# A change to a kernel

A Trainium2 kernel in raw Bass. Each change is traced through the code before it is run; then its result is given, and at the end why.

## The inputs

From the reference program:

~~~python
kernel_name = 'mk_xattn_seq_d1_seqx_r4_1eb0af'
~~~

The reference program's inputs, by name, type and shape:

~~~text
x: float32 [16, 128, 320]
ctx_768: float32 [16, 128, 192]
L0_xattn_Wq: float32 [320, 320]
L0_xattn_Wk: float32 [192, 320]
L0_xattn_Wv: float32 [192, 320]
L0_xattn_Wq_ca: float32 [4, 320]
L0_xattn_Wk_ca: float32 [192, 320]
L0_xattn_Wv_ca: float32 [192, 320]
L0_xattn_Wout: float32 [320, 320]
L0_xattn_b_out: float32 [320]
~~~

## The kernel

This version passes the check below. Parts that the changes do not touch are left out, as marked.

~~~python
from contextlib import ExitStack
import concourse.bass as bass
from concourse import mybir
F32 = mybir.dt.float32
F32R = mybir.dt.float32r
BF16 = mybir.dt.bfloat16
U32 = mybir.dt.uint32
ACT = mybir.ActivationFunctionType
ALU = mybir.AluOpType
AX = mybir.AxisListType
B, S, HID = 16, 128, 320
CAD, T = 192, 4
HEADS = 8
D = HID // HEADS
SCALE = float(D) ** -0.5
KEYS = S - T
PAIRS = B // 2
KC = 3 * D
NC = 3
# ... lines 20 to 26 left out
CP = 2
# ... lines 28 to 30 left out
KL = QW - QC
HALF = 64
TAIL_ROWS = HID - QC
# ... lines 34 to 39 left out
BIAS_ROW = 96
X_SPLIT = 1 + XC
CTX_SPLIT = 1 + CP
P3_PART = [0, 0, 1, 1]
VW_PART = [0, 1, 0, 1]
class At:
    def __init__(self, j, a, b, kind):
        self.j, self.a, self.b, self.kind = j, a, b, kind
        self.par = b % 2
    def lin(self, per, off=0):
        if self.a == 0:
            return per * self.b + off
        return self.j * (per * self.a) + (per * self.b + off)
    def half(self, per, off=0):
        if self.a == 0:
            return per * (self.b // 2) + off
        return self.j * per + (per * (self.b // 2) + off)
    def next(self):
        return At(self.j, self.a, self.b + 1, "next")
class Ring:
    def __init__(self, prologue, first, mid, last, epilogue):
        self.lists = dict(prologue=prologue, first=first, mid=mid, last=last, epilogue=epilogue)
    def no(self, at, name):
        n = {k: len(v) for k, v in self.lists.items()}
        if at == "prologue":
            k = self.lists["prologue"].index(name)
            return k, k % 2
        if at == "epilogue":
            k = n["prologue"] + n["first"] + (PAIRS - 2) * n["mid"] + n["last"]
            k += self.lists["epilogue"].index(name)
            return k, k % 2
        k = self.lists[at.kind].index(name)
        if at.kind == "first":
            k += n["prologue"]
            return k, k % 2
        k += n["prologue"] + n["first"] - n["mid"]
        return at.lin(n["mid"], k), (n["mid"] * at.b + k) % 2
# ... lines 77 to 86 left out
def of_d(late, end, front):
    return (end * ["hsT0"] + ["PV0"] + late * LATE_D[0] + end * ["out0"]
            + front * ["KT2"] + late * LATE_D[1] + end * ["out1"] + ["PV1"]
            + front * ["KT01"] + late * LATE_D[2] + front * ["MsT"] + ["PV2"]
            + late * LATE_D[3] + ["PV3"])
RING_A = Ring(["QM", "MT", "k2T", "QT01", "G0", "V0", "G2", "V1", "XG"],
              of_a(0, 1), of_a(1, 1), of_a(1, 0), ["P3T"])
RING_D = Ring(["CA0", "MsT", "G1", "KT2", "KT01"],
              of_d(1, 0, 1), of_d(0, 1, 1), of_d(0, 1, 0), ["out0", "out1"])
def attention(nc, x, x_cols, x_heads, ctx_cols, ca_cols, ca_picked, Wq, WqT, Wk, Wv, Wq_ca, Wk_ca,
              Wv_ca, Wout, Wout_heads, masks_in, out):
    with ExitStack() as stack:
# ... lines 99 to 102 left out
        def sem(name):
            return stack.enter_context(nc.semaphore(name))
# ... lines 105 to 119 left out
        masks = sb("masks", [128, 2, NC, HEADS, T])
# ... lines 121 to 126 left out
        ca_rows = sb("ca_rows", [128, B, S], BF16)
        ca_now = sb("ca_now", [128, 2, 4, S], BF16)
# ... lines 129 to 144 left out
        k_rows = sb("k_rows", [KC, 2, 2, KEYS])
        k_tail = sb("k_tail", [TAIL_ROWS, 2, 2, KEYS])
        k_moved = sb("k_moved", [HALF + D, 3, 2, KEYS])
        k_tail_moved = sb("k_tail_moved", [HALF + D, 2, 2, KEYS])
# ... lines 149 to 152 left out
        m_stack = sb("m_stack", [S, 2, HEADS, 32], BF16)
        m_rows = sb("m_rows", [128, 2, 2, S], BF16)
        neg_max = sb("neg_max", [S, HEADS])
        max_rest = sb("max_rest", [S, HEADS])
        probs = sb("probs", [S, HEADS, S])
        sums = sb("sums", [S, 2, HEADS])
        recip = sb("recip", [S, 2, HEADS])
        probsT = sb("probsT", [S, HEADS, S])
        hs = sb("hs", [S, 2, XC * XP])
        xg = sb("xg", [S, 2, HEADS, XW])
        by_tile = sb("by_tile", [S, 2, 2 * S])
        hsT_r = [sb(f"hsT_r{i}", [XP, 2, XC, S], F32R) for i in range(2)]
        by_head = sb("by_head", [S, 2, HEADS, HD])
        scores3 = sb("scores3", [S, 2, HT])
        max3 = sb("max3", [S, 2 * HEADS])
        less3 = sb("less3", [S, 2 * HEADS, T])
        exp3 = sb("exp3", [S, 2 * HEADS, T])
        sum3 = sb("sum3", [S, 2, 2 * HEADS])
# ... lines 171 to 175 left out
        turned = [ps("turned0"), ps("turned1")]
# ... lines 177 to 202 left out
        ctx_split = sem("ctx_split")
        x_split = sem("x_split")
        hs_twice = sem("hs_twice")
# ... lines 206 to 215 left out
        d_filled = sem("d_filled")
        d_drained = sem("d_drained")
        scored = sem("scored")
        maxed = sem("maxed")
        max_split = sem("max_split")
        stack_turned = sem("stack_turned")
        placed = sem("placed")
# ... lines 223 to 228 stand in the diff
        inverted = sem("inverted")
        scores3_made = sem("scores3_made")
        max3_made = sem("max3_made")
        less3_made = sem("less3_made")
        exp3_made = sem("exp3_made")
        sum3_made = sem("sum3_made")
# ... lines 235 to 247 left out
        def pairs(engine, body):
            body(At(0, 0, 0, "first"))
            with engine.Fori(0, (PAIRS - 2) // 2) as j:
                body(At(j, 2, 1, "mid"))
                body(At(j, 2, 2, "mid"))
            body(At(0, 0, PAIRS - 1, "last"))
        def unit(at, k):
            return at.lin(4, k)
        @block.sync
        def _(sp):
            def load_x(row, par):
                sp.dma_start(x_sb[:, par], x[bass.ds(row, 2)].rearrange("b s h -> s b h")) \
                    .then_inc(loaded_x[par], 16)
            def load_xT(pair):
                sp.dma_start(xT[:].rearrange("p c n -> p (c n)"),
                             x_cols[bass.ds(pair, 1)].rearrange("o p n -> (o p) n")) \
                    .then_inc(loaded_xT, 16)
            def load_ctx(pair):
                sp.dma_start(ctxT[:].rearrange("p c n -> p (c n)"),
                             ctx_cols[bass.ds(pair, 1)].rearrange("o p n -> (o p) n")) \
                    .then_inc(loaded_ctx, 16)
            def load_xh(pair):
                sp.dma_start(x_h[:].rearrange("p c n -> p (c n)"),
                             x_heads[bass.ds(pair, 1)].rearrange("o p n -> (o p) n")) \
                    .then_inc(loaded_xh, 16)
            def store(b, row):
                sp.dma_start(out[bass.ds(row, 1)].rearrange("b s h -> (b s) h"), out_sb[:, b, :]) \
# ... lines 275 to 290 left out
            sp.wait_ge(ctx_split, CTX_SPLIT)
            load_ctx(1)
            sp.wait_ge(a_filled, RING_A.no("prologue", "XG")[0] + 1)
# ... lines 294 to 296 left out
            def move_k_tail(filled, par):
                sp.wait_ge(d_drained, filled)
                sp.dma_start(k_tail_moved[HALF:HALF + D, par], k_tail[D:2 * D, par]) \
                    .then_inc(k_tail_in_place, 16)
            def move_k(filled):
                sp.wait_ge(d_drained, filled)
# ... lines 303 to 316 left out
            move_q_tail(RING_A.no("prologue", "QM")[0] + 1, 0)
            move_q(RING_A.no("prologue", "QT01")[0] + 1, 0)
            move_k_tail(RING_D.no("prologue", "KT2")[0] + 1, 0)
            move_k(RING_D.no("prologue", "KT01")[0] + 1)
            def body(at):
                more, ahead = at.kind != "last", at.a != 0 or at.b + 2 < PAIRS
                first, par = at.kind == "first", 1 - at.par
                if more:
                    tail_out = fixed(RING_D.no(at, "KT2")[0] + 1)
                    keys_out = fixed(RING_D.no(at, "KT01")[0] + 1)
                    q_tail_out = fixed(RING_A.no(at, "QM")[0] + 1)
                    q_out = fixed(RING_A.no(at, "QT01")[0] + 1)
                if not first:
                    before = [fixed(at.lin(2, b - 2)) for b in range(2)]
                    out_made = [fixed(RING_D.no(at, f"out{b}")[0] + 1) for b in range(2)]
                    if more:
                        row = fixed(at.lin(2, 2))
                if more and ahead:
                    pair = fixed(at.lin(1, 2))
                    x_done = fixed(at.lin(X_SPLIT, 2 * X_SPLIT))
                    ctx_done = fixed(at.lin(CTX_SPLIT, 2 * CTX_SPLIT))
                    xg_made = fixed(RING_A.no(at, "XG")[0] + 1)
                if not first:
                    sp.wait_ge(d_drained, out_made[0])
                    store(0, before[0])
                if more:
                    move_k_tail(tail_out, par)
                if not first:
                    sp.wait_ge(d_drained, out_made[1])
                    store(1, before[1])
                    if more:
                        load_x(row, par)
                if more and ahead:
                    sp.wait_ge(x_split, x_done)
                    load_xT(pair)
                    sp.wait_ge(ctx_split, ctx_done)
                    load_ctx(pair)
                if more:
                    move_q_tail(q_tail_out, par)
                    move_k(keys_out)
                if more and ahead:
                    sp.wait_ge(a_filled, xg_made)
                    load_xh(pair)
                if more:
                    move_q(q_out, par)
            body(At(0, 0, 0, "first"))
            sp.wait_ge(d_drained, RING_D.no(At(0, 0, 0, "first"), "VW3")[0] + 1)
# ... lines 364 to 369 left out
            with sp.Fori(0, (PAIRS - 2) // 2 - 1) as j:
                body(At(j, 2, 1, "mid"))
                body(At(j, 2, 2, "mid"))
            body(At(0, 0, PAIRS - 3, "mid"))
            body(At(0, 0, PAIRS - 2, "mid"))
            body(At(0, 0, PAIRS - 1, "last"))
            for b in range(2):
                sp.wait_ge(d_drained, RING_D.no("epilogue", f"out{b}")[0] + 1)
# ... lines 378 to 381 left out
        def _(pool):
            gp = nc.gpsimd
            gp.memset(ident[:], 0.0).then_inc(made, 1)
            pool.wait_ge(made, 1)
            gp.affine_select(out=ident[:], in_=ident[:], compare_op=ALU.not_equal, fill=1.0, base=0,
                             pattern=[[-1, 128]], channel_multiplier=1).then_inc(made, 1)
            pool.wait_ge(made, 2)
            gp.tensor_copy(ident16[:], ident[:]).then_inc(made, 1)
            gp.memset(m_stack[:, :, :, MAX_COL:], 0.0).then_inc(made, 1)
            pool.wait_ge(made, 4)
            gp.memset(m_stack[:, :, 0:4, MAX_COL:MAX_COL + 3], 1.0).then_inc(made, 1)
            gp.memset(m_stack[:, :, 4:8, MAX_COL + 3:MAX_COL + 6], 1.0).then_inc(made, 1)
            gp.memset(zeros[:], 0.0).then_inc(zeroed, 1)
            gp.memset(xg[:, :, :, HD:HD + 1], 1.0)
            gp.memset(xg[:, :, :, HD + 1:], 0.0).then_inc(made, 1)
            pool.wait_ge(loaded_caT, 16)
            by_token = caT[:].rearrange("c r (b t) -> c r b t", t=T)
            for r in range(2):
                gp.tensor_tensor(ca_diff[:, r].rearrange("c (b t) -> c b t", t=TD),
# ... lines 401 to 403 left out
            for b in range(2):
                gp.memset(out_sb[:, b, 0:2], 0.0).then_inc(out_free[b], 16)
            def split(src, rest, parts, base, done):
                gp.tensor_tensor(parts[:, 0, :], src, zeros[:, 0:2 * HT], ALU.add).then_inc(done, 1)
                pool.wait_ge(done, base + 1)
                gp.tensor_tensor(rest[:, :], src, parts[:, 0, :], ALU.subtract).then_inc(done, 1)
                pool.wait_ge(done, base + 2)
                gp.tensor_tensor(parts[:, 1, :], rest[:, :], zeros[:, 0:2 * HT], ALU.add) \
                    .then_inc(done, 1)
                pool.wait_ge(done, base + 3)
            def low_inputs(at):
                for src, parts, per, done in ((xT, xT_r, X_SPLIT, x_split),
                                              (ctxT, ctxT_r, CTX_SPLIT, ctx_split)):
                    pool.wait_ge(done, at.lin(per, per + 1))
                    for c in range(per - 1):
                        gp.tensor_tensor(parts[1][:, c, :], src[:, c, :], parts[0][:, c, :],
                                         ALU.subtract).then_inc(done, 1)
            def stack_m(at):
                base = at.lin(9, 9)
                pool.wait_ge(a_drained, RING_A.no(at, "MT")[0] + 1)
                split(m[:, :], m_rest, m_parts, base, m_step)
                for slot, part in sorted(enumerate(M_PART), key=lambda sp: -sp[1]):
# ... lines 426 to 428 left out
                    if part == 2:
                        less = m_parts[:, 1, :].rearrange("k (bh t) -> k bh t", t=T)
                        gp.tensor_tensor(dst, src, less, ALU.subtract).then_inc(m_step, 1)
                    else:
                        gp.tensor_copy(dst, src).then_inc(m_step, 1)
            def low_weight(w, parts, full, n):
                pool.wait_ge(w_high, n)
                gp.tensor_tensor(parts[:, full + 1:], w[:, 0:full], parts[:, 0:full], ALU.subtract) \
                    .then_inc(w_parts, 1)
                pool.wait_ge(w_parts, 2 * n - 1)
                gp.tensor_tensor(parts[64:XP, full], w[64:XP, full], parts[64:XP, full],
                                 ALU.subtract).then_inc(w_parts, 1)
                pool.wait_ge(w_parts, 2 * n)
# ... lines 442 to 447 stand in the diff
            def body(at):
                if at.kind != "last":
                    low_inputs(at)
                if at.kind != "first":
# ... lines 452 to 457 stand in the diff
                if at.kind == "last":
                    pool.wait_ge(d_drained, RING_D.no(at, "PV3")[0] + 1)
                    twice(1)
            pairs(pool, body)
        @block.scalar
        def _(act):
            def copy(dst, src, scale=1.0):
                return nc.scalar.activation(dst, src, ACT.Copy, scale=scale)
            def piece(at, name):
                n, bank = RING_A.no(at, name)
# ... lines 468 to 475 left out
            copy(xT_r[0][:], xT[:]).then_inc(x_split, 1)
            act.wait_ge(loaded_ctx, 16)
            copy(ctxT_r[0][:], ctxT[:]).then_inc(ctx_split, 1)
            def high_weight(w, parts, full):
                copy(parts[:, 0:full + 1], w[:]).then_inc(w_high, 1)
            act.wait_ge(loaded_wk, 16)
            high_weight(wk, wk_r, CP - 1)
            def setup(name):
# ... lines 484 to 491 left out
                else:
                    ins = g_out(copy, src, int(name[1]))
                ins.then_inc(a_drained, 1)
            def front(at, name):
                par = 0 if at == "prologue" else 1 - at.par
                src = piece(at, name)
                if name == "MT":
                    ins = copy(m[:, :].rearrange("k (b n) -> k b n", b=2),
                               src[:, 0:2 * KL].rearrange("k (b n) -> k b n", b=2)[:, :, HID - QC:KL])
                elif name == "XG":
                    ins = copy(xg[:, :, :, 0:HD], src[:, 0:2 * HEADS * HD]
                               .rearrange("k (b h n) -> k b h n", b=2, h=HEADS))
                elif name == "QT01":
                    ins = copy(qT[:, par, 0:2, :], src[0:KC, :].rearrange("p (c n) -> p c n", c=2),
                               SCALE)
                elif name == "QM":
                    ins = copy(qT[0:KL, par, 2, :], src[0:KL, 0:2 * S], SCALE)
                ins.then_inc(a_drained, 1)
            def values(src, par, b):
                copy(v_sb[0:KEYS, par, b, :], src[0:KEYS, 0:HID]).then_inc(a_drained, 1)
# ... lines 512 to 515 left out
            def high_x(at):
                act.wait_ge(a_filled, RING_A.ago(at, "QT01")[0] + 1)
                act.wait_ge(loaded_xT, at.lin(16, 32))
                copy(xT_r[0][:], xT[:]).then_inc(x_split, 1)
            def high_ctx(at):
                act.wait_ge(a_filled, RING_A.ago(at, "V1")[0] + 1)
                act.wait_ge(loaded_ctx, at.lin(16, 32))
                copy(ctxT_r[0][:], ctxT[:]).then_inc(ctx_split, 1)
            def high_hidden(at, b):
                if b == 0:
                    n, bank = RING_D.no(at, "hsT0")
                    act.wait_ge(d_filled, n + 1)
# ... lines 528 to 531 left out
                copy(hsT_r[0][:, b], src[:, 0:XC * S].rearrange("p (c n) -> p c n", c=XC)) \
                    .then_inc(hs_high, 1)
            def exps_turned(n):
                for half in range(2):
                    act.wait_ge(turned_full, n * 2 + (half + 1))
                    nc.scalar.activation(probsT[:, 4 * half:4 * half + 4, :],
                                         turned[half].rearrange("k (h q) -> k h q", h=4), ACT.Exp) \
                        .then_inc(exped, 1)
# ... lines 540 to 548 left out
            front("prologue", "QM")
            act.wait_ge(loaded_wv, 16)
            high_weight(wv, wv_r, CP - 1)
            front("prologue", "MT")
            setup("k2T")
            front("prologue", "QT01")
# ... lines 555 to 558 left out
            front("prologue", "XG")
# ... lines 560 to 562 left out
                act.wait_ge(less3_made, at.lin(1, 1))
                nc.scalar.activation(exp3[:], less3[:], ACT.Exp, scale=SCALE).then_inc(exp3_made, 1)
            def copy_probs3(at):
                src = piece(at, "P3T")
                copy(probs3T[:, :, :], src[:, 0:2 * S].rearrange("p (b n) -> p b n", b=2)) \
                    .then_inc(a_drained, 1)
            def copy_tiles(at, k):
# ... lines 570 to 575 stand in the diff
                    high_x(at)
# ... lines 577 to 591 stand in the diff
                if more:
                    front(at, "QM")
                    front(at, "MT")
# ... lines 595 to 600 stand in the diff
                    front(at, "QT01")
            pairs(act, body)
            for b in range(2):
                act.wait_ge(last_turned, b + 1)
                copy(hsT_r[0][:, b], scores[b][:, 0:XC * S].rearrange("p (c n) -> p c n", c=XC)) \
                    .then_inc(hs_high, 1)
            copy_probs3("epilogue")
        @block.vector
        def _(dve):
            v = nc.vector
            def copy(dst, src):
                return v.tensor_copy(dst, src)
            def piece(at, name):
                n, bank = RING_D.no(at, name)
                dve.wait_ge(d_filled, n + 1)
# ... lines 616 to 620 left out
            v.memset(ca_now[:].bitcast(U32), 0)
# ... lines 622 to 624 left out
            v.tensor_tensor(wq[:, :, HID:QW].rearrange("p c (h t) -> p c h t", h=HEADS),
                            wca_t[:].unsqueeze(2).broadcast_to([XP, XC, HEADS, T]),
# ... lines 627 to 629 left out
            copy(wq_r[:, 0:XC], wq[:]).then_inc(wq_split, 1)
# ... lines 631 to 650 left out
                            .broadcast_to([S, B, 4, T])
                            for t in (ca_parts[:, 0, :], ca_parts[:, 1, :], ca_rest[:, :])]
                    if part == 2:
                        v.tensor_tensor(dst, wide[2], wide[1], ALU.subtract).then_inc(ca_split, 1)
                    else:
                        v.tensor_copy(dst, wide[part]).then_inc(ca_split, 1)
# ... lines 657 to 666 stand in the diff
                    if name == "v2T":
                        for c in range(NC):
                            rows = KC if c < NC - 1 else BIAS_ROW
                            ins = v.tensor_tensor(
                                v2_blocks[0:rows, c].rearrange("p b (h t) -> p b h t", h=HEADS),
                                src[0:rows, c * B * T:(c + 1) * B * T]
                                    .rearrange("p (b t) -> p b t", b=B)
                                    .unsqueeze(2).broadcast_to([rows, B, HEADS, T]),
                                hmask[0:rows, c].unsqueeze(1).broadcast_to([rows, B, HEADS, T]),
                                ALU.mult)
                    elif name == "CA1":
                        ins = ca_rows_out(src, 1)
                    else:
                        n = int(name[2])
                        copy(vw_parts[0][:, n, :], src[:, 0:HID]).then_inc(vw_high, 1)
# ... lines 682 to 684 left out
                    ins.then_inc(d_drained, 1)
            def front(at, name):
                par = 0 if at == "prologue" else 1 - at.par
                src = piece(at, name)
                if name == "KT01":
                    ins = copy(k_rows[:].rearrange("p c b k -> p (c b k)"), src[0:KC, 0:4 * KEYS])
                elif name == "KT2":
                    ins = copy(k_tail[:, par].rearrange("p b k -> p (b k)"),
                               src[0:TAIL_ROWS, 0:2 * KEYS])
                else:
                    ins = copy(m_rows[:, :, :, :],
                               src[:, 0:2 * S].bitcast(BF16)
                                   .rearrange("p (b g n) -> p b g n", b=2, g=2))
                ins.then_inc(d_drained, 1)
            def maxima(n, keys):
                for half in range(2):
                    dve.wait_ge(scored, n * 2 + (half + 1))
# ... lines 702 to 704 left out
            def split_max(at, b):
                done, base = at.lin(8, 4 * b), at.lin(2, b)
                part = ca_stack[:, bass.ds(base, 1), :, MAX_COL:MAX_COL + 6] \
# ... lines 708 to 711 left out
                copy(part[:, :, :, :, 0], whole).then_inc(max_split, 1)
# ... lines 713 to 716 left out
                copy(part[:, :, :, :, 1], rest).then_inc(max_split, 1)
# ... lines 718 to 720 left out
            def place(at, b):
                dve.wait_ge(stack_turned, at.lin(2, b + 1))
                src = scores[0].bitcast(BF16)
                for j in range(4):
                    rows = slice(32 * j, 32 * j + 32)
                    last = copy(ca_less[rows, j, :], src[rows, 0:S])
                last.then_inc(placed, 1)
            def turned_copy(n, keys):
                for half in range(2):
                    dve.wait_ge(turned_full, n * 2 + (half + 1))
                    copy(probsT[0:keys, 4 * half:4 * half + 4, :],
                         turned[half][0:keys, :].rearrange("k (h q) -> k h q", h=4)) \
                        .then_inc(turned_out, 1)
            def norm(at, k):
                n = unit(at, k)
                if k < 2:
                    src = piece(at, f"PV{k}")[:, 2 * S:4 * S] \
                        .rearrange("q (h n) -> q h n", h=HEADS)
                    v.reciprocal(recip[:, k, :], src[:, :, HD]).then_inc(inverted, 1)
                    dve.wait_ge(inverted, n + 1)
                    v.tensor_tensor(by_head[:, k], src[:, :, 0:HD],
                                    recip[:, k, :].unsqueeze(2).broadcast_to([S, HEADS, HD]),
                                    ALU.mult).then_inc(d_drained, 1)
# ... lines 744 to 748 left out
                v.tensor_tensor(hs[:, k - 2, 0:HID].rearrange("q (h d) -> q h d", h=HEADS),
                                src[:, 0:HID].rearrange("q (h d) -> q h d", h=HEADS),
                                recip[:, k % 2, :].unsqueeze(2).broadcast_to([S, HEADS, D]),
                                ALU.mult).then_inc(d_drained, 1)
            def over_heads(at, k):
                dve.wait_ge(d_drained, RING_D.no(at, f"PV{k}")[0] + 1)
# ... lines 755 to 757 left out
            def softmax3_start(at):
# ... lines 759 to 762 left out
                v.tensor_tensor(less3[:], src,
                                max3[:].unsqueeze(2).broadcast_to([S, 2 * HEADS, T]),
                                ALU.subtract).then_inc(less3_made, 1)
            def softmax3_end(at):
                dve.wait_ge(exp3_made, at.lin(1, 1))
                v.tensor_reduce(sum3[:, 0, :], exp3[:], AX.X, ALU.add).then_inc(sum3_made, 1)
                dve.wait_ge(sum3_made, at.lin(1, 1))
                v.reciprocal(sum3[:, 1, :], sum3[:, 0, :]).then_inc(inv3_made, 1)
                dve.wait_ge(inv3_made, at.lin(1, 1))
                v.tensor_tensor(p3[:].rearrange("q b (h t) -> q (b h) t", t=T), exp3[:],
                                sum3[:, 1, :].unsqueeze(2).broadcast_to([S, 2 * HEADS, T]),
                                ALU.mult).then_inc(probs3_made, 1)
                dve.wait_ge(probs3_made, at.lin(3, 1))
                wide = p3[:].unsqueeze(2).broadcast_to([S, 2, 2, HT])
                copy(probs3[:, :, 0:2, :], wide).then_inc(probs3_made, 1)
                dve.wait_ge(probs3_made, at.lin(3, 2))
                v.tensor_tensor(probs3[:, :, 2:4, :], wide, probs3[:, :, 0:2, :],
                                ALU.subtract).then_inc(probs3_made, 1)
            def low_hidden(at, b):
                src = piece(at, "hsT0") if b == 0 else scores[1]
                dve.wait_ge(hs_high, at.lin(2, b - 1))
                v.tensor_tensor(hsT_r[1][:, b], src[:, 0:XC * S].rearrange("p (c n) -> p c n", c=XC),
                                hsT_r[0][:, b], ALU.subtract) \
                    .then_inc(d_drained if b == 0 else hidden_low, 1)
# ... lines 787 to 791 left out
            def finish(at, b, par):
                src = piece(at, f"out{b}")
                if at == "epilogue":
# ... lines 795 to 799 left out
                v.tensor_tensor(out_sb[:, b, :], src[:, 0:HID], x_sb[:, par, b, :], ALU.add) \
                    .then_inc(d_drained, 1)
            def low_ctx():
                dve.wait_ge(ctx_split, 1)
                v.tensor_tensor(ctxT_r[1][:], ctxT[:], ctxT_r[0][:], ALU.subtract) \
                    .then_inc(ctx_split, CP)
            def stack_m():
                dve.wait_ge(a_drained, RING_A.no("prologue", "MT")[0] + 1)
                copy(m_parts[:, 0, :], m[:, :]).then_inc(m_step, 1)
# ... lines 809 to 812 left out
                copy(m_parts[:, 1, :], m_rest[:, :]).then_inc(m_step, 1)
# ... lines 814 to 816 left out
                for slot, part in enumerate(M_PART):
                    dst = m_stack[:, :, :, T * slot:T * slot + T].rearrange("k b h t -> k (b h) t")
                    if part == 2:
                        v.tensor_tensor(dst, wide[2], wide[1], ALU.subtract).then_inc(m_step, 1)
                    else:
                        copy(dst, wide[part]).then_inc(m_step, 1)
            dve.wait_ge(loaded_ca, 16)
# ... lines 824 to 830 stand in the diff
            maxima(0, S)
            split_max(At(0, 0, 0, "first"), 0)
            g_out(lambda o, i, mask: v.tensor_scalar(o, i, mask, None, ALU.mult),
                  piece("prologue", "G1"), 1).then_inc(d_drained, 1)
            front("prologue", "KT2")
            place(At(0, 0, 0, "first"), 0)
            front("prologue", "KT01")
            def body(at):
                more, first = at.kind != "last", at.kind == "first"
                maxima(unit(at, 1), S)
# ... lines 841 to 843 left out
                if more:
# ... lines 845 to 848 left out
                if not more:
# ... lines 850 to 855 left out
                if more:
                    front(at, "KT2")
                maxima(unit(at, 2), KEYS)
# ... lines 859 to 862 left out
                if more:
# ... lines 864 to 866 left out
                turned_copy(unit(at, 2), KEYS)
                maxima(unit(at, 3), KEYS)
                if not more:
                    norm(at, 1)
                    over_heads(at, 1)
                    softmax3_start(at)
                if more:
                    front(at, "KT01")
# ... lines 875 to 885 stand in the diff
                if first:
                    late(at, 3)
                if more:
                    place(at.next(), 0)
# ... lines 890 to 897 stand in the diff
            finish("epilogue", 1, (PAIRS - 1) % 2)
        @block.tensor
        def _(pe):
            mm = nc.tensor.matmul
            def fill_a(at, name):
                n, bank = RING_A.no(at, name)
# ... lines 904 to 906 left out
            def fill_d(at, name):
                n, bank = RING_D.no(at, name)
                if not (isinstance(n, int) and n < 2):
                    pe.wait_ge(d_drained, n - 1)
                return bank_d[bank]
            def got_a(at, name):
                pe.wait_ge(a_drained, RING_A.no(at, name)[0] + 1)
            def got_d(at, name):
                pe.wait_ge(d_drained, RING_D.no(at, name)[0] + 1)
            def turn(dst, src, rows, eye=None):
                return nc.tensor.transpose(dst, src, (ident if eye is None else eye)[0:rows, 0:rows])
# ... lines 918 to 922 left out
            def setup(name):
# ... lines 924 to 927 left out
                else:
# ... lines 929 to 931 left out
                    for c in range(NC):
                        rows, heads = (KC, 3) if c < 2 else (HID - 2 * KC, 2)
                        width = B * heads * TD
                        last = mm(dst[0:KC, c * B * 3 * TD:c * B * 3 * TD + width],
                                  wqT[0:rows, c, r * KC:(r + 1) * KC],
                                  k2_blocks[0:rows, c, :, 0:heads * TD], start=True, stop=True)
                last.then_inc(d_filled if name == "G1" else a_filled, 1)
# ... lines 939 to 948 left out
            def late(at, step):
                for name in LATE_D[step]:
# ... lines 951 to 953 left out
                    elif name[:2] == "VW":
# ... lines 955 to 958 left out
                        for c in range(NC):
                            rows = KC if c < NC - 1 else BIAS_ROW + 1
                            last = mm(dst[:, 0:HID],
                                      v2_blocks[0:rows, c, 4 * n:4 * n + 4, :]
                                          .rearrange("p b n -> p (b n)"),
                                      wout_heads[0:rows, c, :], start=c == 0, stop=c == NC - 1)
                    else:
                        last = turn_ca(dst, 1)
                    last.then_inc(d_filled, 1)
# ... lines 968 to 972 left out
            def front(at, name):
# ... lines 974 to 977 left out
                if name in ("QM", "QT01"):
                    if name == "QM":
                        pe.wait_ge(x_split, split(X_SPLIT))
                    for i, q in enumerate((2,) if name == "QM" else (0, 1)):
                        rows = KL if q == 2 else KC
                        last = passes(dst[0:rows, i * 2 * S:(i + 1) * 2 * S], X_PASSES,
                                      lambda w, half, c: wq_r[:, w, Q_CHUNKS[q]],
                                      lambda w, half, c: xT_r[half][:, c, :])
                elif name == "XG":
                    row = 0 if at == "prologue" else at.lin(2, 2)
                    pe.wait_ge(loaded_xh, split(16))
                    for b in range(2):
                        for r in range(NC):
                            heads = 3 if r < 2 else 2
                            last = mm(dst[:, (HEADS * b + 3 * r) * HD:(HEADS * b + 3 * r + heads) * HD],
                                      x_h[:, r, b * S:(b + 1) * S],
                                      g_blocks[:, r, bass.ds(row + b, 1), 0:heads, :]
                                          .rearrange("p b j n -> p (b j n)"),
                                      start=True, stop=True)
                elif name == "MT":
# ... lines 998 to 1001 left out
                elif name in ("KT01", "KT2"):
                    if name == "KT2":
                        pe.wait_ge(ctx_split, split(CTX_SPLIT))
                    for i, k in enumerate((0, 1) if name == "KT01" else (2,)):
                        rows = TAIL_ROWS if k == 2 else KC
                        last = passes(dst[0:rows, i * 2 * KEYS:(i + 1) * 2 * KEYS], C_PASSES,
                                      lambda w, half, c: wk_r[:, w, KC * k:KC * k + rows],
                                      lambda w, half, c: ctxT_r[half][:, c, :]
                                      .rearrange("p (b k) -> p b k", b=2)[:, :, 0:KEYS])
                elif name in ("V0", "V1"):
                    b = int(name[1])
                    last = passes(dst[0:KEYS, 0:HID], C_PASSES,
                                  lambda w, half, c: ctxT_r[half][:, c, b * S:b * S + KEYS],
# ... lines 1015 to 1023 left out
                last.then_inc(a_filled if a else d_filled, 1)
            def channel_scores(n, at, b):
                for half in range(2):
                    for k in range(4):
                        last = mm(scores[half][:, k * S:(k + 1) * S],
                                  ca_now[:, b, k, :], m_rows[:, b, half, :],
                                  start=True, stop=True)
                    last.then_inc(scored, 1)
            def turn_stack(at, b):
                pe.wait_ge(max_split, at.lin(8, 4 * b + 4))
                turn(scores[0].bitcast(BF16)[:, 0:S],
                     ca_stack[:, bass.ds(at.lin(2, b), 1)].rearrange("q o j n -> q (o j n)"),
                     S, ident16).then_inc(stack_turned, 1)
            def scores_turned(at, b):
                pe.wait_ge(placed, at.lin(2, b + 1))
                for half in range(2):
                    mm(turned[half][:, :], m_rows[:, b, half, :],
                       ca_less[:, :, :].rearrange("p j q -> p (j q)"), start=True, stop=True) \
                        .then_inc(turned_full, 1)
            def token_scores(at, b):
                tok = slice(b * S, (b + 1) * S)
                low, high = slice(0, D), slice(HALF, HALF + D)
# ... lines 1046 to 1051 left out
                for k in range(4):
                    for half, qs, ks in ((0, q_low, k_low), (1, q_high, k_high)):
                        ins = mm(scores[half][:, k * KEYS:(k + 1) * KEYS], qs[k], ks[k],
                                 start=True, stop=True)
                        if k == 3:
                            ins.then_inc(scored, 1)
            def turn_probs(n, keys):
                for half in range(2):
                    pe.wait_ge(exped, n * 2 + (half + 1))
                    for k in range(4):
                        last = turn(turned[half][0:keys, k * S:(k + 1) * S],
                                    probs[:, 4 * half + k, 0:keys], S)
                    last.then_inc(turned_full, 1)
            def weigh_tiles(at, k):
                n = unit(at, k)
                dst = fill_d(at, f"PV{k}")
                for half in range(2):
                    pe.wait_ge(exped, n * 2 + (half + 1))
                    for j in range(4):
                        last = mm(dst[XW * j:XW * j + XW, half * S:(half + 1) * S],
                                  xg[:, k, 4 * half + j, :], probsT[:, 4 * half + j, :],
                                  start=True, stop=True)
                last.then_inc(tiles_weighed, 1)
            def turn_tiles(at, k):
                pe.wait_ge(tiles_out, at.lin(2, k + 1))
                dst = bank_d[RING_D.no(at, f"PV{k}")[1]]
                for half in range(2):
                    last = turn(dst[:, (2 + half) * S:(3 + half) * S],
                                by_tile[:, k, half * S:(half + 1) * S], S)
                last.then_inc(d_filled, 1)
            def weigh(at, k):
                b, keys = k % 2, KEYS
                dst = fill_d(at, f"PV{k}")
                for h in range(HEADS):
                    if h % 4 == 0:
                        pe.wait_ge(turned_out, at.lin(4, 2 * b + (h // 4 + 1)))
# ... lines 1088 to 1095 stand in the diff
                    last = turn(dst[:, c * S:(c + 1) * S], hs[:, b, c * XP:(c + 1) * XP], S)
                return last
            def turn_hidden(at, b):
                if b == 0:
                    dst, done = fill_d(at, "hsT0"), d_filled
                else:
                    pe.wait_ge(maxed, at.lin(8, 4))
                    dst, done = scores[1], hidden_turned
                pe.wait_ge(hs_twice, at.lin(2, b - 1))
                turn_chunks(dst, b).then_inc(done, 1)
            def turn_last(b):
                pe.wait_ge(hs_twice, 2 * (PAIRS - 1) + b + 1)
                turn_chunks(scores[b], b).then_inc(last_turned, 1)
            def turn_probs3(at):
                dst = fill_a(at, "P3T")
                pe.wait_ge(probs3_made, 3 * PAIRS if at == "epilogue" else at.lin(3))
                for b in range(2):
                    last = turn(dst[:, b * S:(b + 1) * S],
                                probs3[:, b].rearrange("q j n -> q (j n)").bitcast(F32), S)
                last.then_inc(a_filled, 1)
            def add_probs3(at, b, dst, **group):
                got_a(at, "P3T")
                pe.wait_ge(vw_stacked, 16 * 16)
                seq = B - 2 + b if at == "epilogue" else at.lin(2, b - 2)
                return mm(dst[:, 0:HID], probs3T[:, b, :],
                          vw_stack[:, bass.ds(seq, 1), :].rearrange("p g n -> p (g n)"), **group)
            def add_hidden(at, b, dst, first, last):
                if at == "epilogue":
                    pe.wait_ge(last_low, b + 1)
                elif b == 0:
                    got_d(at, "hsT0")
                else:
                    pe.wait_ge(hidden_low, at.lin(1))
                pe.wait_ge(w_parts, 6)
# ... lines 1130 to 1144 stand in the diff
            pe.wait_ge(ca_split, 4 + len(CA_PART))
            dst = fill_d("prologue", "CA0")
            turn_ca(dst, 0).then_inc(d_filled, 1)
            front("prologue", "MT")
            setup("k2T")
            front("prologue", "QT01")
            pe.wait_ge(made, 6)
            front("prologue", "MsT")
            setup("G0")
            got_d("prologue", "MsT")
            channel_scores(0, At(0, 0, 0, "first"), 0)
            setup("G1")
            pe.wait_ge(w_parts, 4)
            front("prologue", "V0")
            front("prologue", "KT2")
            turn_stack(At(0, 0, 0, "first"), 0)
            setup("G2")
            front("prologue", "V1")
            front("prologue", "KT01")
            got_a("prologue", "G2")
            got_d("prologue", "G1")
            front("prologue", "XG")
            def body(at):
                more, first = at.kind != "last", at.kind == "first"
                scores_turned(at, 0)
# ... lines 1170 to 1176 stand in the diff
                if first:
                    turn_tiles(at, 0)
                    late(at, 0)
# ... lines 1180 to 1185 stand in the diff
                    front(at, "KT2")
                scores_turned(at, 1)
                pe.wait_ge(q_in_place, at.lin(64, 64))
                pe.wait_ge(k_in_place, at.lin(48, 48))
                if not first:
                    pe.wait_ge(hidden_low, at.lin(1))
                token_scores(at, 0)
                if first:
                    late(at, 1)
                else:
                    project(at, 1)
                weigh_tiles(at, 1)
                if more:
# ... lines 1199 to 1223 stand in the diff
                weigh(at, 3)
            pairs(pe, body)
            dst = fill_d("epilogue", "out0")
            add_hidden("epilogue", 0, dst, True, False)
            turn_last(1)
            turn_probs3("epilogue")
            add_probs3("epilogue", 0, dst, start=False, stop=True).then_inc(d_filled, 1)
            dst = fill_d("epilogue", "out1")
            add_probs3("epilogue", 1, dst, start=True, stop=False)
            add_hidden("epilogue", 1, dst, False, True).then_inc(d_filled, 1)
def kernel(**inputs):
# ... lines 1235 to 1239 left out
    def by_chunks(a, chunks, rows):
        full = np.zeros((chunks * rows,) + a.shape[1:], a.dtype)
        full[:a.shape[0]] = a
        return full.reshape(chunks, rows, *a.shape[1:]).swapaxes(0, 1)
# ... lines 1244 to 1255 left out
    ca = ctx[:, KEYS:].reshape(B * T, CAD).T
    picked = np.linspace(0, CAD - 1, S).astype(np.int64)
    heads_out = by_chunks(w["Wout"], NC, KC).copy()
    heads_out[BIAS_ROW, NC - 1] = w["b_out"]
    own = np.zeros((HID, HEADS, T), np.float32)
    for h in range(HEADS):
        own[h * D:(h + 1) * D, h] = 1.0
    masks = np.zeros((128, 2, NC, HEADS, T), np.float32)
    masks[:, 0] = twice(own)
    masks[0:KC, 1] = by_chunks(own, NC, KC)
    sent = {
# ... lines 1267 to 1271 left out
        "ca_picked": ca[picked],
# ... lines 1273 to 1284 left out
    for name, a in sent.items():
        a = np.ascontiguousarray(a)
        arrays[f"in_{name}"] = a
        args.append(nc.dram_tensor(f"in_{name}", a.shape, mb.dt.from_np(a.dtype), kind="ExternalInput").ap())
    args.append(nc.dram_tensor("out_0", (B, S, HID), mb.dt.float32, kind="ExternalOutput").ap())
# ... lines 1290 to 1292 left out
~~~

## The check

Each version is built for the chip and then run in the instruction-level simulator with its race detector on. The run must end, and the outputs must be finite and agree with the reference within bounds. A version can fail by a data race, a semaphore race, a deadlock, NaN or inf, wrong values, a read of memory that it has not written, or a refusal by the build. The simulator fills memory that was never written with NaN and refuses most reads of bytes that still belong to an earlier tile.

## Change 1, to the kernel above

~~~diff
--- before.py
+++ after.py
@@ -223,6 +223,7 @@
         exped = sem("exped")
         turned_full = sem("turned_full")
         turned_out = sem("turned_out")
+        picked = sem("picked")
         ca_diff_made = sem("ca_diff_made")
         tiles_weighed = sem("tiles_weighed")
         tiles_out = sem("tiles_out")
@@ -442,6 +443,18 @@
             low_weight(wk, wk_r, CP - 1, 1)
             low_weight(wv, wv_r, CP - 1, 2)
             low_weight(wout, wout_r, XC - 1, 3)
+            def pick_ca(at):
+                pool.wait_ge(scored, at.lin(8, 4))
+                pool.wait_ge(ctx_split, at.lin(CTX_SPLIT, 2 * CTX_SPLIT))
+                if at.kind != "first":
+                    pool.wait_ge(hs_twice, at.lin(2))
+                if at.kind != "first":
+                    pool.wait_ge(d_drained, RING_D.no(At(0, 0, 0, "first"), "CA1")[0] + 1)
+                for j in range(4):
+                    rows = slice(32 * j, 32 * j + 32)
+                    gp.tensor_copy(ca_now[rows, :, j, :],
+                                   ca_rows[rows, bass.ds(at.lin(2, 2), 2), :]).then_inc(picked, 1)
+                    pool.wait_ge(picked, at.lin(4, j + 1))
             def twice(b):
                 gp.tensor_tensor(hs[:, b, HID:], hs[:, b, HID - 64:HID], zeros[:, 0:64], ALU.add) \
                     .then_inc(hs_twice, 1)
@@ -452,6 +465,7 @@
                     pool.wait_ge(d_drained, RING_D.ago(at, "PV3")[0] + 1)
                     twice(1)
                 if at.kind != "last":
+                    pick_ca(at)
                     stack_m(at)
                 pool.wait_ge(d_drained, RING_D.no(at, "PV2")[0] + 1)
                 twice(0)
@@ -570,6 +584,12 @@
                 n, bank = RING_D.no(at, f"PV{k}")
                 act.wait_ge(tiles_weighed, at.lin(2, k + 1))
                 copy(by_tile[:, k, :], bank_d[bank][:, 0:2 * S]).then_inc(tiles_out, 1)
+            def copy_turned(n):
+                for half in range(2):
+                    act.wait_ge(turned_full, n * 2 + (half + 1))
+                    copy(probsT[0:KEYS, 4 * half:4 * half + 4, :],
+                         turned[half][0:KEYS, :].rearrange("k (h q) -> k h q", h=4)) \
+                        .then_inc(turned_out, 1)
             def body(at):
                 more, first = at.kind != "last", at.kind == "first"
                 if more:
@@ -577,15 +597,15 @@
                 if not first:
                     values_before(at, 0)
                     values_before(at, 1)
+                exps_turned(unit(at, 0))
                 if more:
                     high_ctx(at)
-                exps_turned(unit(at, 0))
                 if not first:
                     high_hidden(at, 0)
-                    copy_probs3(at)
                 copy_tiles(at, 0)
                 if not first:
                     high_hidden(at, 1)
+                    copy_probs3(at)
                 exps_turned(unit(at, 1))
                 exps(unit(at, 2), 0, KEYS)
                 copy_tiles(at, 1)
@@ -595,6 +615,7 @@
                     front(at, "XG")
                     exps3(at)
                 exps(unit(at, 3), 1, KEYS)
+                copy_turned(unit(at, 3))
                 if not more:
                     exps3(at)
                 if more:
@@ -657,10 +678,6 @@
             def ca_rows_out(src, n):
                 return copy(ca_rows[:, 8 * n:8 * n + 8, :],
                             src.bitcast(BF16).rearrange("p (b q) -> p b q", b=8))
-            def pick_ca(row):
-                for j in range(4):
-                    rows = slice(32 * j, 32 * j + 32)
-                    copy(ca_now[rows, :, j, :], ca_rows[rows, bass.ds(row, 2), :])
             def late(at, step):
                 for name in LATE_D[step]:
                     src = piece(at, name)
@@ -824,7 +841,9 @@
             stack_ca()
             ca_rows_out(piece("prologue", "CA0"), 0).then_inc(d_drained, 1)
             dve.wait_ge(d_drained, RING_D.no("prologue", "CA0")[0] + 1)
-            pick_ca(0)
+            for j in range(4):
+                rows = slice(32 * j, 32 * j + 32)
+                copy(ca_now[rows, :, j, :], ca_rows[rows, 0:2, :])
             stack_m()
             low_ctx()
             front("prologue", "MsT")
@@ -875,11 +894,8 @@
                 if first:
                     late(at, 2)
                 if more:
-                    softmax3_end(at)
-                    pick_ca(at.lin(2, 2))
                     front(at, "MsT")
                 norm(at, 2)
-                turned_copy(unit(at, 3), KEYS)
                 if more:
                     maxima(unit(at, 4), S)
                     split_max(at.next(), 0)
@@ -890,8 +906,7 @@
                 else:
                     last_hidden(0)
                 norm(at, 3)
-                if not more:
-                    softmax3_end(at)
+                softmax3_end(at)
             pairs(dve, body)
             last_hidden(1)
             finish("epilogue", 0, (PAIRS - 1) % 2)
@@ -1088,8 +1103,6 @@
                     v_at = HEAD_ORDER[h] * D
                     last = mm(dst[:, h * D:(h + 1) * D], probsT[0:keys, h, :],
                               v_sb[0:keys, at.par, b, v_at:v_at + D], start=True, stop=True)
-                    if k == 3 and h == HEADS - 2 and at.kind != "last":
-                        turn_stack(at.next(), 0)
                 last.then_inc(d_filled, 1)
             def turn_chunks(dst, b):
                 for c in range(XC):
@@ -1130,15 +1143,18 @@
                 for i, (w, half, c) in enumerate(X_PASSES):
                     ins = mm(dst[:, 0:HID], hsT_r[half][:, b, c, :], wout_r[:, w, :],
                              start=first and i == 0, stop=last and i == len(X_PASSES) - 1)
-                    if b == 0 and i == 2 and at != "epilogue":
+                    if b == 0 and i == 3 and at != "epilogue":
+                        turn_tiles(at, 0)
                         turn_stack(at, 1)
                 return ins
             def project(at, b):
                 dst = fill_d(at, f"out{b}")
-                add_probs3(at, b, dst, start=True, stop=False)
                 if b == 0:
-                    turn_tiles(at, 0)
-                add_hidden(at, b, dst, False, True).then_inc(d_filled, 1)
+                    add_hidden(at, b, dst, True, False)
+                    add_probs3(at, b, dst, start=False, stop=True).then_inc(d_filled, 1)
+                else:
+                    add_probs3(at, b, dst, start=True, stop=False)
+                    add_hidden(at, b, dst, False, True).then_inc(d_filled, 1)
             pe.wait_ge(made, 3)
             pe.wait_ge(wq_split, 4)
             front("prologue", "QM")
@@ -1170,7 +1186,6 @@
                 channel_scores(unit(at, 1), at, 1)
                 if not first:
                     turn_hidden(at, 0)
-                    turn_probs3(at)
                 if first:
                     pe.wait_ge(made, 7)
                 weigh_tiles(at, 0)
@@ -1180,6 +1195,7 @@
                     turn_stack(at, 1)
                 else:
                     turn_hidden(at, 1)
+                    turn_probs3(at)
                     project(at, 0)
                 pe.wait_ge(k_tail_in_place, at.lin(16, 16))
                 if more:
@@ -1199,25 +1215,27 @@
                     front(at, "QM")
                 turn_tiles(at, 1)
                 turn_probs(unit(at, 2), KEYS)
+                if more:
+                    front(at, "MT")
                 token_scores(at, 1)
-                if more:
-                    front(at, "MT")
                 if more:
                     front(at, "KT01")
                     front(at, "XG")
                 if first:
                     late(at, 2)
                 if more:
-                    front(at, "QT01")
                     front(at, "MsT")
                 weigh(at, 2)
                 turn_probs(unit(at, 3), KEYS)
                 if more:
                     got_d(at, "MsT")
+                    pe.wait_ge(picked, at.lin(4, 4))
                     channel_scores(unit(at, 4), at.next(), 0)
                     if first:
                         late(at, 3)
+                    front(at, "QT01")
                     front(at, "V0")
+                    turn_stack(at.next(), 0)
                     front(at, "V1")
                 else:
                     turn_last(0)
~~~

### Trace

1. Hunks in order.
   - A new semaphore `picked`.
   - Pool gains `pick_ca(at)`, touching `ca_now`, `ca_rows` and waits on `scored`, `ctx_split`, `hs_twice`, `d_drained`. It is called before `stack_m`.
   - ACT gains `copy_turned` (`turned`, `probsT`, `turned_out`).
   - ACT `high_ctx` moves after `exps_turned(unit 0)`, and `copy_probs3` moves after `high_hidden(at, 1)`.
   - `copy_turned(unit 3)` follows `exps(unit 3)`.
   - DVE loses `pick_ca` and the unit 3 `turned_copy`. The prologue pick becomes static, and `softmax3_end` moves to the end of the body.
   - PE: `turn_stack(next, 0)` leaves `weigh` and goes between V0 and V1. `turn_tiles(at, 0)` and `turn_stack(at, 1)` sit at i == 3 of `add_hidden`. `project(0)` puts the hidden matmuls first. `turn_probs3` moves later, MT moves ahead of `token_scores(at, 1)`, QT01 moves after the unit 4 scores, and there is a wait on `picked`.

2. Can Pool overwrite `ca_now` while PE reads it? Each unit adds 2 to `scored`, 8 per pair. `at.lin(8, 4)` is 4 for pair 0, 12 for pair 1 and 52 for pair 6, which is after the second `channel_scores` of the pair in every case. The next reader, unit 4, has `pe.wait_ge(picked, at.lin(4, 4))`: 4, 8, ..., 28. Pool makes 4 increments per pair, each waited on. Both directions close.

3. Who writes `ca_rows` before Pool reads it? Pair 0 reads rows 2:4, which CA0 wrote (0:8). DVE drained CA0 before MsT, PE waited for MsT before scoring, and Pool waits for `scored`. That chain also covers the prologue writes of `ca_now`. CA1 writes rows 8:16, disjoint from 2:4. From pair 1 on, Pool waits for CA1's number. Pair 6 has row 14, so 14:16 stays in bounds; in the loop j = 2, b = 2 gives 8 + 6 = 14. The operands are bf16 in SBUF, with equal 32-partition ranges on both sides, legal for GpSimd.

4. Do Pool's other waits hang? `ctx_split` at 3p + 6: `low_inputs` starts at 3p + 4 and adds 2, so its own work meets it. `hs_twice` at 2p: p first-half and p second-half increments precede it, since `twice(1)` for p-1 is issued just before. `low_inputs` waits for ACT's `high_ctx`, now after `exps_turned(unit 0)`. That needs PE `scores_turned(at, 0)`, the first item of the body, which waits only for `placed`. PE `turn_hidden(at, 1)` needs `twice(1)`, hence `high_ctx`; ACT reaches it without needing `turn_hidden(at, 1)`. No cycle.

5. Ring A order. PE fills P3T, QM, MT, XG, QT01, V0, V1. ACT drains P3T, QM, MT, XG, QT01, then V0 and V1 in the next body. `of_a` is left out, but the relative fill order equals the old one, because QT01 was already behind XG and before V0. P3T needs the V0 before it drained, and `values_before` does that early. V1 needs QT01 drained: ACT does it after `copy_turned(unit 3)`, which needs `turn_probs(unit 3)`, earlier on PE. `high_x` still waits for the earlier QT01 before overwriting `xT_r`.

6. Ring D order. PE fills hsT0, PV0, out0, KT2, out1, PV1, KT01, MsT, PV2, PV3, as `of_d` lists. In the first body late(2) precedes MsT and late(3) precedes PV3. Does `project(0)` hang now that `got_d(at, "hsT0")` comes before `turn_tiles(at, 0)`? DVE's drain of hsT0 precedes norm(0) in ring order, and it needs only `high_hidden(at, 0)`. If DVE placed norm(0) first, the counts would already be wrong. Then `turn_tiles` needs `tiles_out` from ACT `copy_tiles(at, 0)`, which waits for `weigh_tiles(at, 0)`, issued earlier.

7. PE then reaches `add_probs3`, waiting for `copy_probs3`. ACT gets there after `high_hidden(at, 1)`, whose `hidden_turned` comes from `turn_hidden(at, 1)`, ahead of `turn_probs3`. It closes. For the accumulation, `add_hidden` starts with start=True and `add_probs3` ends with stop=True. The transposes between them go to PV0's bank and `scores[0]`; out0 is the ring number after PV0, thus the other bank in mid pairs. The Trainium skill's PSUM page has a first_mm clear bits only over its own bank and quadrants, so the out0 sum survives. i == 3 exists if `X_PASSES` has at least four entries. The list is left out, but the weight layout has 2·XC − 1 slices, with XC three by the 384-wide padding, and each of the five slices needs a pass.

8. `turned_out` now has two incrementers. DVE gives 4p+1 and 4p+2 for unit 2; ACT gives 4p+3 and 4p+4. ACT waits for `turned_full` of unit 3, which PE raises only after `weigh(at, 2)` passed its wait for 4p+2. DVE's next increments follow a `turned_full` raised after `weigh(at, 3)` passed 4p+4. Each wait can therefore be met by one set of increments only.

9. `probsT` and `turned` reuse. ACT overwrites `probsT` after the unit 3 transposes, which are behind weigh(2)'s matmuls in PE order; the PSUM and TensorE pages state that matmuls complete in program order. `scores_turned` of the next pair writes `turned` after weigh(3) waited for ACT's copies. `exps_turned` then writes `probsT` on a later `turned_full`. All ordered.

10. `scores[0]` and `turn_stack(next, 0)` between V0 and V1. It waits for `max_split`, which DVE raises after the unit 4 maxima. DVE before that has MsT and norm(2), both fed earlier by PE, and late(3) in the first body is also issued earlier. `place(next, 0)` waits for `stack_turned`, then norm(3) waits for PV3. PE does not need norm(3) before that. Unit 4's scores overwrite banks whose exps were waited for in `turn_probs(unit 3)`.

11. `softmax3_end` late. `probs3_made` is 3p at PE in pair p, raised at the end of DVE body p-1. WAR on `probs3`: DVE writes after PV3 of pair p, which PE filled after `turn_probs3`. `exp3` is rewritten by ACT only after `less3_made` of the next pair, behind the previous end on DVE. In the last pair, `exps3` follows `copy_turned(unit 3)`, needing only PE transposes; the epilogue waits for 24 = 3·8.

12. Did the removed unit 3 `turned_copy` order anything else on DVE? It implied that `exps(unit 3)` had finished, for `sums`. The lines of norm for k ≥ 2 are partly left out. In pairs with more, maxima(unit 4) waits for `scored`, behind `turn_probs(unit 3)`; in the last pair `last_hidden(0)` depends on ACT copies issued after those exps. Norm(2) still has the unit 2 `turned_copy` before it.

13. MT before `token_scores(at, 1)`. Its bank follows QM and waits for P3T's drain; ACT reaches MT after `copy_tiles(at, 1)`, whose weighing precedes. Pool's `stack_m` waits for MT's drain, and MsT follows on PE. The operand lines of MT are left out.

14. Weighing. No certain fault appears. The riskiest new access is Pool's write of `ca_now`, closed by `pool.wait_ge(scored, at.lin(8, 4))` and PE's wait on `picked`. Next comes the shared `turned_out`, closed by PE's own order. What remains is left-out lines around MT and norm. The forecast is a pass.

Verdict before the run: it passes the check (chance of passing: 86 in 100).

### Result

The version passed the check. It also gave the right result on a Trainium2 chip.

## Why change 1 passed

A near version failed with a data race:

~~~text
RaceCondition: Serialization hazard (Pool instruction with Q7 core 2 reading SBUF partitions 32-47 then Pool instruction with Q7 core 0 reading SBUF partitions 32-47): the earlier instruction is Pool instruction #29 and engine Pool is only synchronized with Pool instructions through #24 when the current instruction issues; two Q7 cores both reading, or both writing, the same 16 SBUF partitions at the same time can corrupt data and hang the Pool engine (seen on trn2 hardware). Make the Pool engine wait for the earlier instruction's completion before it issues the current one.
Earlier instruction:
[cut]
~~~

From that version to this one:

~~~diff
--- before.py
+++ after.py
@@ -446,11 +446,14 @@
             def pick_ca(at):
                 pool.wait_ge(scored, at.lin(8, 4))
+                pool.wait_ge(ctx_split, at.lin(CTX_SPLIT, 2 * CTX_SPLIT))
+                if at.kind != "first":
+                    pool.wait_ge(hs_twice, at.lin(2))
                 if at.kind != "first":
                     pool.wait_ge(d_drained, RING_D.no(At(0, 0, 0, "first"), "CA1")[0] + 1)
                 for j in range(4):
                     rows = slice(32 * j, 32 * j + 32)
-                    last = gp.tensor_copy(ca_now[rows, :, j, :],
-                                          ca_rows[rows, bass.ds(at.lin(2, 2), 2), :])
-                last.then_inc(picked, 1)
+                    gp.tensor_copy(ca_now[rows, :, j, :],
+                                   ca_rows[rows, bass.ds(at.lin(2, 2), 2), :]).then_inc(picked, 1)
+                    pool.wait_ge(picked, at.lin(4, j + 1))
             def twice(b):
                 gp.tensor_tensor(hs[:, b, HID:], hs[:, b, HID - 64:HID], zeros[:, 0:64], ALU.add) \
@@ -1227,5 +1230,5 @@
                 if more:
                     got_d(at, "MsT")
-                    pe.wait_ge(picked, at.lin(1, 1))
+                    pe.wait_ge(picked, at.lin(4, 4))
                     channel_scores(unit(at, 4), at.next(), 0)
                     if first:
~~~

The fragile place is Pool's new `pick_ca`. Its copies start at partitions 0, 32, 64 and 96, and Pool's neighbouring operations start at 0.

The message gives the rule: two Q7 cores may not both read, or both write, the same 16 partitions at once. In a Pool instruction the cores are counted from the operand's start partition. A start-0 operand has core 2 on 32-47; the `j` = 1 copy has core 0 there. The skill's GPSIMD page adds that consecutive Pool instructions are no barrier between cores.

The near version had one increment after four unwaited copies, and no wait on Pool's own earlier work. Its #29 read 32-47 with core 2, so it is not the `j` = 0 copy, which covers 0-31. It is likely the last `ctxT` subtract of `low_inputs`: five subtracts would follow #24, if `XC` is 3.

Here `pool.wait_ge(ctx_split, at.lin(CTX_SPLIT, 2 * CTX_SPLIT))` waits for value 6 in pair 0, after that subtract. `pool.wait_ge(hs_twice, at.lin(2))` covers `twice(1)` in later pairs. `pool.wait_ge(picked, at.lin(4, j + 1))` separates the copies and holds `stack_m` behind the fourth. PE's wait became `at.lin(4, 4)` to match four increments per pair. The earlier kernel made these copies on DVE, so Pool cores never met them.

The trace in hindsight. The forecast was right, but no step tested the risk that the near version shows. Step 3 checked dtype and partition ranges of the copies, and step 4 read the `ctx_split` and `hs_twice` waits only for whether they could hang. Neither saw that they keep Q7 cores apart. Step 2 did close `ca_now` between Pool and PE, and step 8 closed the two incrementers of `turned_out`. Steps 5, 7, 12 and 13 rested partly on left-out lines: `of_a`, `X_PASSES` with `XC`, norm for `k` of 2 or more, and the MT operands. The pass settles those doubts for the simulator, and the chip run gave the right result.

To carry over. When copies on partition slices move to Pool, list each Pool neighbour's start partition, count the Q7 cores from it, and check that a completion wait separates any two instructions whose different cores touch the same 16 partitions.
